# A change to a kernel

A Trainium2 kernel in raw Bass. Each change is traced through the code before it is run; then its result is given, and at the end why.

## The inputs

The reference program's inputs, by name, type and shape:

~~~text
L0_attn_hidden_states: float32 [1, 1024, 512]
L0_attn_W_in: float32 [2048, 512]
L0_attn_conv_w: float32 [1024, 4]
L0_attn_conv_b: float32 [1024]
L0_attn_Wx: float32 [64, 1024]
L0_attn_dt_ln_w: float32 [32]
L0_attn_b_ln_w: float32 [16]
L0_attn_c_ln_w: float32 [16]
L0_attn_Wdt: float32 [1024, 32]
L0_attn_dt_bias: float32 [1024]
L0_attn_A: float32 [1024, 16]
L0_attn_D_param: float32 [1024]
L0_attn_W_out: float32 [512, 1024]
L0_ffn_weight: float32 [512, 512]
L0_ffn_lora_A: float32 [8, 512, 16]
L0_ffn_lora_B: float32 [8, 16, 512]
L0_ffn_gw1: float32 [32, 512]
L0_ffn_gb1: float32 [32]
L0_ffn_ln_gamma: float32 [32]
L0_ffn_ln_beta: float32 [32]
L0_ffn_gw2: float32 [8, 32]
L0_ffn_gb2: float32 [8]
L0_c: float32 [1, 512]
L0_wmod: float32 [512, 3072]
~~~

## The kernel

This version passes the check below. Parts that the changes do not touch are left out, as marked.

~~~python
from contextlib import ExitStack
import concourse.bass as bass
from concourse import mybir
F32 = mybir.dt.float32
U32 = mybir.dt.uint32
ALU = mybir.AluOpType
ACT = mybir.ActivationFunctionType
AX_X = mybir.AxisListType.X
P = 128
T = 1024
H = 512
D = 1024
NS = 16
R = 32
KW = 4
NE, TOPK, ER, GH = 8, 2, 16, 32
# ... lines 17 to 19 left out
TC = 256
CHUNKS = T // TC
TT = TC // P
NT = T // P
KH = H // P
KD = D // P
PAIRS = KD // 2
UNITS = CHUNKS * NS
SLOTS = NS
SIDE = 4
N_DRIVE, N_DECAY, N_BREP = 3, 2, 2
NB = 2
XW = R + 2 * NS
CW, CB, DP, AC = 0, KD * KW, KD * KW + KD, KD * KW + 2 * KD
DCOLS = AC + NS * KD
# ... lines 35 to 54 stand in the diff
    return {n: (i % SIDE, i // SIDE + 1) for i, n in enumerate(names)}
def adaln_block(nc, x, w_in_u, w_in_g, dcols_d, w_x, w_dt, w_out, w_ffn, lora_a, lora_b, gw1, gw2,
                rows_d, c_d, w_mod, ident_d, iota_d, out):
    jobs = plan_jobs()
    b_scratch = nc.dram_tensor("b_scratch", (CHUNKS, NS, TC), F32, kind="Internal").ap()
    x2_scratch = nc.dram_tensor("x2_scratch", (T, H), F32, kind="Internal").ap()
    with ExitStack() as ctx:
# ... lines 62 to 65 left out
        wu = sb("wu", [P, KH, D])
        wg = sb("wg", [P, KH, D])
        wo = sb("wo", [P, KD, H])
# ... lines 69 to 71 left out
        wx = sb("wx", [P, KD, XW])
# ... lines 73 to 84 left out
        big = sb("big", [P, 6, KD * TC])
        wmod = big[:, :, :].rearrange("p a b -> p (a b)").rearrange("p (k n) -> p k n", k=KH)
        drive = [big[:, i, :].rearrange("p (d t) -> p d t", d=KD) for i in range(N_DRIVE)]
        acc = big[:, 3, :].rearrange("p (t d) -> p t d", t=TT)
        decay = [big[:, 4 + i, :].rearrange("p (d t) -> p d t", d=KD) for i in range(N_DECAY)]
# ... lines 90 to 93 left out
        xin = sb("xin", [P, TT, H])
        xn = sb("xn", [P, TT, H])
        hT = [sb(f"hT{i}", [P, KH, TC]) for i in range(2)]
        upre = [sb(f"upre{i}", [P, 2, KW - 1 + TC]) for i in range(2)]
        halo = sb("halo", [P, KD, KW - 1])
        xh = sb("xh", [P, KD, TC])
        u = [sb(f"u{i}", [P, KD, TC]) for i in range(2)]
        ssT = upre[0][0:XW, 0, 0:TC]
        bT = upre[1][0:R + NS, 0, 0:TC]
        ghT = upre[1][0:GH, 1, 0:TC]
# ... lines 104 to 108 left out
        delta = sb("delta", [P, KD, TC])
        du = sb("du", [P, KD, TC])
        brep = [sb(f"brep{i}", [P, NB, TC]) for i in range(N_BREP)]
        carry = sb("carry", [P, NS, KD])
        inj = [sb(f"inj{i}", [P, NS, KD]) for i in range(2)]
        stat = sb("stat", [P, TT, 6])
        mv = sb("mv", [P, TT, 2])
        rstd = sb("rstd", [P, TT, 1])
        mhalf = sb("mhalf", [P, 8])
        xres = sb("xres", [P, TT, H])
        gth = [sb(f"gth{i}", [P, 2, TC]) for i in range(2)]
        h2T = sb("h2T", [P, KH, TC])
        tmp = gth[0][:].rearrange("p i t -> p (i t)")
# ... lines 122 to 125 left out
        gh = sb("gh", [P, TT, GH])
# ... lines 127 to 139 left out
        stT = [ctx.enter_context(nc.psum_tensor(f"stT{i}", [P, KD * P], F32)) for i in range(2)]
        bank_ready = [sem(f"bank_ready{i}") for i in range(SIDE)]
        bank_free = [sem(f"bank_free{i}") for i in range(SIDE)]
        loads = ["c", "consts", "wm0", "wm1", "wm2", "wu", "wx", "wg", "wo", "wf", "small", "lora"]
        loaded = {n: sem(f"ld_{n}") for n in loads}
        n_load = {}
        xin_loaded, xres_loaded = sem("xin_loaded"), sem("xres_loaded")
# ... lines 147 to 153 left out
        var_ready, rstd_ready, xn_ready, xin_used = sem("var_ready"), sem("rstd_ready"), sem("xn_ready"), sem("xin_used")
        hT_ready, taps_ready, conv_done, halo_saved = sem("hT_ready"), sem("taps_ready"), sem("conv_done"), sem("halo_saved")
        tanh_ready, u_ready = sem("tanh_ready"), sem("u_ready")
        ssT_ready, ms_ready, rinv_ready, ssn_ready = sem("ssT_ready"), sem("ms_ready"), sem("rinv_ready"), sem("ssn_ready")
# ... lines 158 to 162 left out
        gth_ready, z_ready = sem("gth_ready"), sem("z_ready")
        x2_ready = sem("x2_ready")
        h2T_ready, x2m_ready = sem("h2T_ready"), sem("x2m_ready")
        gvar_ready, grstd_ready, gh_ready = sem("gvar_ready"), sem("grstd_ready"), sem("gh_ready")
# ... lines 167 to 169 left out
        def psum(name):
            return side[jobs[name][0]]
        def wait_job(eng, name):
            bank, nth = jobs[name]
            eng.wait_ge(bank_ready[bank], nth)
# ... lines 175 to 184 left out
            eng.wait_ge(loaded[name], 16 * n_load[name])
        def xn_front(c):
            return TT * (c + 1 + max(0, c - 2))
        def xn_back(c):
            return TT * (min(c + 3, CHUNKS) + c + 1)
        def slots():
# ... lines 191 to 200 stand in the diff
        block = ctx.enter_context(nc.Block())
        @block.sync
        def _(sp):
            def load(group, dst, src):
                n_load[group] = n_load.get(group, 0) + 1
                sp.dma_start(dst, src).then_inc(loaded[group], 16)
            load("c", ccol[:, 0, :], c_d)
            load("wm0", wmod[:, :, 0:1024], w_mod[:, :, 0:1024])
            xt = x.rearrange("(c t p) h -> c p t h", p=P, t=TT)
            sp.dma_start(xin[:], xt[0]).then_inc(xin_loaded, 16)
            load("consts", ident[:], ident_d)
            load("consts", iota[:], iota_d)
            load("consts", dcols[:], dcols_d)
            load("consts", rows[:], rows_d.broadcast_to([P, ROWS]))
            load("wu", wu[:], w_in_u)
            load("wx", wx[:], w_x)
            load("wx", wdt[:], w_dt)
# ... lines 218 to 231 stand in the diff
                if g % NB == 0 and 0 <= g < UNITS:
                    j = g // NB
                    if g % NS == 0:
                        sp.wait_ge(b_stored, 16 * (g // NS + 1))
                    if j >= N_BREP:
                        sp.wait_ge(drive_ready, NB * (j - N_BREP) + NB)
                    cc, n = g // NS, g % NS
                    src = b_scratch[cc:cc + 1, n:n + NB, :].broadcast_to([P, NB, TC])
                    sp.dma_start(brep[j % N_BREP][:], src).then_inc(brep_loaded[j % N_BREP], 16)
                if c == -1 and slot == 15:
                    load("wg", wg[:], w_in_g)
                    load("wo", wo[:], w_out)
                    load("wf", wf[:], w_ffn)
                    load("small", wg1[:], gw1)
# ... lines 246 to 252 stand in the diff
            sp.wait_ge(x2_stored, 16 * CHUNKS)
            sp.wait_ge(turned, TT * UNITS)
            sp.wait_ge(carried, UNITS - NS)
            sp.dma_start(x2r[:], x2_scratch.rearrange("(t p) h -> p t h", p=P)).then_inc(x2_back, 16)
            for t in range(NT):
                sp.wait_ge(fin_ready, t + 1)
                sp.dma_start(out[t * P:(t + 1) * P, :], fin[:, t % 4, :]).then_inc(out_stored[t % 4], 16)
            for i in range(4):
                sp.wait_ge(out_stored[i], 16 * NT // 4)
        @block.tensor
        def _(pe):
            def begin(name):
                bank, nth = jobs[name]
                if nth > 1:
                    pe.wait_ge(bank_free[bank], nth - 1)
                return side[bank]
            def end(name, ins):
                ins.then_inc(bank_ready[jobs[name][0]], 1)
            def mod_row(r):
                ps = begin(f"mod{r}")
                wait_load(pe, f"wm{r // 2}")
                for k in range(KH):
                    last = pe.matmul(ps[:, :], cbc[:, k, :], wmod[:, k, r * H:(r + 1) * H],
                                     start=(k == 0), stop=(k == KH - 1))
                end(f"mod{r}", last)
            def mod_cols(name, n_rows):
                ps = begin(name)
                pe.wait_ge(mrow_ready, n_rows)
                for i in range(2):
                    for k in range(KH):
                        last = pe.matmul(ps[:, i * KH + k:i * KH + k + 1], mrow[0:1, i, k * P:(k + 1) * P],
                                         ones[0:1, 0:1], start=True, stop=True)
                end(name, last)
            def turn_tokens(job, src):
                for j in range(2):
                    ps = begin(job(j))
                    for k in range(2):
                        for t in range(TT):
                            f = (2 * j + k) * P
                            last = pe.transpose(ps[:, k * TC + t * P:k * TC + (t + 1) * P],
                                                src[:, t, f:f + P], ident[:])
                    end(job(j), last)
            def project_pair(name, weights, q, rhs):
                ps = begin(name)
                for i in range(2):
                    d0 = (2 * q + i) * P
                    for k in range(KH):
# ... lines 300 to 333 stand in the diff
                        for i in range(2):
                            d0 = (2 * q + i) * P
# ... lines 336 to 343 stand in the diff
                        for i in range(2):
                            for t in range(TT):
                                d0 = (2 * q + i) * P
# ... lines 347 to 369 stand in the diff
                    wait_load(pe, "lora")
                    for t in range(TT):
                        for k in range(KH):
# ... lines 373 to 399 stand in the diff
                        last = pe.matmul(ps[:, t * NE:(t + 1) * NE], ghT[:, t * P:(t + 1) * P], wg2[:, :],
                                         start=True, stop=True)
                    end(f"gt.{c}", last)
            pe.wait_ge(consts_set, 1)
            wait_load(pe, "consts")
            pe.wait_ge(c_ready, 1)
            mod_row(SA)
            mod_row(CA)
            mod_cols("modA", 2)
# ... lines 409 to 418 stand in the diff
                    mod_cols("modB", 4)
                if 0 <= c < CHUNKS:
                    g = c * NS + slot
                    for t in range(TT):
                        k = TT * g + t
                        pe.wait_ge(scanned, g + 1)
                        if k >= 2:
                            pe.wait_ge(added, k - 1)
                        for d in range(KD):
                            last = pe.transpose(stT[k % 2][:, d * P:(d + 1) * P],
                                                drive[g % N_DRIVE][:, d, t * P:(t + 1) * P], ident[:])
                        last.then_inc(turned, 1)
            ps = begin("count")
            pe.wait_ge(hot_ready, 1)
            for t in range(NT):
                last = pe.matmul(ps[:, 0:TOPK * NE], ones[:], hot[:, t, :, :].rearrange("p k e -> p (k e)"),
                                 start=(t == 0), stop=(t == NT - 1))
            end("count", last)
            pe.wait_ge(lw_ready, 1)
            for j in range(2):
                ps = begin(f"lwT{j}")
                for i in range(NT // 2):
                    last = pe.transpose(ps[:, i * P:(i + 1) * P], lw[:, j * NT // 2 + i, :], ident[:])
                end(f"lwT{j}", last)
            for t in range(NT):
                ps = begin(f"lo{t}")
                pe.wait_ge(lwT_ready, t // (NT // 2) + 1)
                end(f"lo{t}", pe.matmul(ps[:, :], lwT[:, t, :], wlb[:, :], start=True, stop=True))
        @block.scalar
        def _(act):
            def evacuate_norm(job, dst, shift, ready):
                for j in range(2):
                    wait_job(act, job(j))
                    for i in range(2):
                        k = 2 * j + i
                        ins = act.activation(dst[:, k, :], psum(job(j))[:, i * TC:(i + 1) * TC], ACT.Identity,
                                             bias=mcol[:, shift, k:k + 1], scale=mcol[:, shift + 1, k:k + 1])
# ... lines 456 to 469 stand in the diff
                    wait_job(act, name)
                    if c >= 1 and q == 1:
                        act.wait_ge(b_stored, 16 * c)
                    if 4 * c + q >= 2:
                        act.wait_ge(conv_done, 4 * c + q - 1)
                        act.wait_ge(halo_saved, 4 * c + q - 1)
                    act.activation(upre[q % 2][:, :, KW - 1:], psum(name)[:, :].rearrange("p (i t) -> p i t", i=2),
                                   ACT.Copy).then_inc(taps_ready, 1)
                    for i in range(2):
                        d = 2 * q + i
                        ins = act.activation(xh[:, d, :], psum(name)[:, i * TC:(i + 1) * TC], ACT.Identity,
                                             bias=dcols[:, CB + d:CB + d + 1],
                                             scale=dcols[:, CW + d * KW + KW - 1:CW + d * KW + KW])
# ... lines 483 to 500 stand in the diff
                        act.wait_ge(b_stored, 16 * c)
                    act.activation(dtT[0:R, :], psum(name)[0:R, 0:TC], ACT.Copy).then_inc(dtT_ready, 1)
                    act.activation(bT[R:R + NS, :], psum(name)[R:R + NS, 0:TC], ACT.Copy).then_inc(bT_ready, 1)
# ... lines 504 to 510 stand in the diff
                        wait_job(act, f"dt{q}.{c}")
                        ins = act.activation(log[:, q * 512:(q + 1) * 512], psum(f"dt{q}.{c}")[:, :], ACT.Abs)
                        ins.then_inc(act_chain, 1)
                    act.wait_ge(act_chain, 5 * c + 4)
# ... lines 515 to 543 stand in the diff
                    act.sem_inc(free(f"ghT.{c}"), 1)
            wait_load(act, "c")
            act.activation(ccol[:, 1, :], ccol[:, 0, :], ACT.Tanh, scale=0.5).then_inc(c_tanh, 1)
            def mod_row_out(r, i, n):
                wait_job(act, f"mod{r}")
                act.activation(mrow[0:1, i, :], psum(f"mod{r}")[0:1, :], ACT.Copy,
                               ).then_inc(mrow_ready, 1)
                act.wait_ge(mrow_ready, n)
                act.sem_inc(free(f"mod{r}"), 1)
# ... lines 553 to 562 stand in the diff
                    mod_row_out(CBM, 1, 4)
                g = c * NS + slot + 2
                if 0 <= g < UNITS:
                    cc, n = g // NS, g % NS
                    if g == 0:
                        act.wait_ge(consts_set, 2)
                    if n == 0:
                        act.wait_ge(delta_ready, PAIRS * (cc + 1))
                    if g >= N_DECAY:
                        act.wait_ge(scanned, g - N_DECAY + 1)
                    for d in range(KD):
# ... lines 574 to 579 stand in the diff
            for j in range(2):
                wait_job(act, f"lwT{j}")
                half = NT // 2
                act.activation(lwT[:, j * half:(j + 1) * half, :].rearrange("p t n -> p (t n)"),
                               psum(f"lwT{j}")[:, :], ACT.Copy).then_inc(lwT_ready, 1)
                act.wait_ge(lwT_ready, j + 1)
                act.sem_inc(free(f"lwT{j}"), 1)
        @block.gpsimd
        def _(pool):
            chain = Chain(pool, pool_chain)
            pool.memset(mhalf[:], -0.5)
            chain(pool.memset(halo[:], 0.0))
# ... lines 592 to 617 stand in the diff
                    pool.wait_ge(u_ready, 2 * (c + 2))
                    pool.tensor_tensor(du[:], delta[:], u[(c + 1) % 2][:], ALU.mult).then_inc(du_ready, 1)
                g = c * NS + slot + 2
                if 0 <= g < UNITS:
                    j = g // NB
# ... lines 623 to 629 left out
                    pool.wait_ge(brep_loaded[j % N_BREP], 16 * (j // N_BREP + 1))
                    if g >= N_DRIVE:
                        pool.wait_ge(turned, TT * (g - N_DRIVE + 1))
                        if g - N_DRIVE < UNITS - NS:
                            pool.wait_ge(carried, g - N_DRIVE + 1)
# ... lines 635 to 640 stand in the diff
            state = {"var": 0}
            def norm_stats(src):
                for t in range(TT):
                    ins = dve.bn_stats(stat[:, t, :], src[:, t, :])
                chain(ins)
# ... lines 646 to 648 left out
                dve.tensor_scalar(rstd[:], mv[:, :, 1:2], LN_EPS, None, ALU.add).then_inc(var_ready, 1)
                state["var"] += 1
            def normalise(src):
                dve.wait_ge(rstd_ready, state["var"])
                for t in range(TT):
# ... lines 654 to 671 stand in the diff
                    for tap in range(KW - 1):
                        for i in range(2):
                            d = 2 * q + i
                            ins = dve.scalar_tensor_tensor(
                                out=xh[:, d, :], in0=pre[:, i, tap:tap + TC],
# ... lines 677 to 681 left out
                            chain(ins)
                    d = 2 * q + 1
                    chain(ins)
                    dve.scalar_tensor_tensor(
                        out=xh[:, d, :], in0=pre[:, 1, KW - 2:KW - 2 + TC],
# ... lines 687 to 700 stand in the diff
                    dve.sem_inc(free(name), 1)
                    chain(dve.tensor_tensor(sq[:], ss[:], ss[:], ALU.mult))
                    dve.tensor_reduce(rinv[:, :, 0], sq[:, :, 0:R], AX_X, ALU.add)
                    chain(dve.tensor_reduce(rinv[:, :, 1:3],
                                            sq[:, :, R:].rearrange("p t (g n) -> p t g n", n=NS), AX_X, ALU.add))
# ... lines 706 to 711 stand in the diff
                            ins = dve.scalar_tensor_tensor(
# ... lines 713 to 719 stand in the diff
                    for q in range(PAIRS):
                        ins = dve.scalar_tensor_tensor(
                            out=delta[:, 2 * q:2 * q + 2, :].rearrange("p d t -> p (d t)"),
                            in0=psum(f"dt{q}.{c}")[:, :], scalar=0.0,
                            in1=xh[:, 2 * q:2 * q + 2, :].rearrange("p d t -> p (d t)"),
                            op0=ALU.max, op1=ALU.add)
                        ins.then_inc(delta_ready, 1)
                    for q in range(PAIRS):
                        dve.wait_ge(delta_ready, PAIRS * c + q + 1)
                        dve.sem_inc(free(f"dt{q}.{c}"), 1)
                    if c >= 1:
# ... lines 731 to 739 stand in the diff
                            d = 2 * q + i
                            ins = dve.scalar_tensor_tensor(
                                out=uc[:, d, :], in0=uc[:, d, :], scalar=dcols[:, DP + d:DP + d + 1],
                                in1=psum(f"y{q}.{c}")[:, i * TC:(i + 1) * TC], op0=ALU.mult, op1=ALU.add)
                            if i == 0:
# ... lines 745 to 752 stand in the diff
                                                       op0=ALU.add, op1=ALU.mult))
                        dve.sem_inc(free(f"g{q}.{c}"), 1)
# ... lines 755 to 762 stand in the diff
                        dve.wait_ge(xres_loaded, 16 * (c + 1))
# ... lines 764 to 776 stand in the diff
                                            psum(name)[:, 0:TT * GH].rearrange("p (t n) -> p t n", t=TT), ALU.add))
                    dve.sem_inc(free(name), 1)
                    for t in range(TT):
                        ins = dve.bn_stats(stat2[:, t, :], gh[:, t, :])
                    chain(ins)
                    for t in range(TT):
# ... lines 783 to 788 stand in the diff
                                                ALU.subtract, ALU.mult)
                    chain(ins)
                    chain(dve.tensor_tensor(gh[:], gh[:], rows[:, None, R_GAM:R_GAM + GH].broadcast_to([P, TT, GH]),
                                            ALU.mult))
# ... lines 793 to 800 stand in the diff
                        dve.wait_ge(x2m_ready, TT * c + t)
# ... lines 802 to 808 stand in the diff
                                            psum(name)[:, 0:TT * NE].rearrange("p (t n) -> p t n", t=TT), ALU.add))
                    dve.sem_inc(free(name), 1)
                    for t in range(TT):
                        ins = dve.max(topv[:, TT * c + t, :], gates[:, t, :])
                    chain(ins)
# ... lines 814 to 816 left out
            def keep_last(g):
                if g < UNITS - NS:
# ... lines 819 to 821 left out
            def scan(g):
                dve.wait_ge(decay_ready, g + 1)
                dve.wait_ge(drive_ready, g + 1)
                v = drive[g % N_DRIVE]
                if g >= NS:
                    chain(dve.tensor_tensor(v[:, :, 0:1], v[:, :, 0:1],
                                            inj[g // NS % 2][:, g % NS, :].rearrange("p (d o) -> p d o", o=1), ALU.add))
                flat = v.rearrange("p d t -> p (d t)")
                dve.tensor_tensor_scan(flat, decay[g % N_DECAY].rearrange("p d t -> p (d t)"), flat, 0.0,
                                       ALU.mult, ALU.add).then_inc(scanned, 1)
# ... lines 832 to 846 left out
            def gate_row(r, dst):
                wait_job(dve, f"mod{r}")
                ps = psum(f"mod{r}")
                chain(dve.tensor_scalar(dst[:], ps[:, :], 0.0, 2.0, ALU.is_ge, ALU.mult))
                chain(dve.tensor_scalar(dst[:], dst[:], -1.0, None, ALU.add))
                chain(dve.tensor_scalar(tmp, ps[:, :], -1.0, None, ALU.mult))
                chain(dve.scalar_tensor_tensor(out=tmp, in0=ps[:, :], scalar=0.25, in1=tmp,
# ... lines 854 to 856 left out
            def mod_cols(name, i, n_ready):
                wait_job(dve, name)
                chain(dve.tensor_copy(mcol[:, i, :], psum(name)[:, 0:KH]))
                chain(dve.tensor_scalar(mcol[:, i + 1, :], psum(name)[:, KH:2 * KH], 1.0, None, ALU.add))
# ... lines 861 to 874 left out
            for c, slot in slots():
                g = c * NS + slot
                if 0 < g <= UNITS:
                    if slot == 0 and g < UNITS:
                        keep_last(g - 1)
# ... lines 880 to 895 stand in the diff
                    add_states(g - 1)
            chain(dve.tensor_copy(idx[:], topi[:, :, 0:TOPK]))
            dve.tensor_tensor(hot[:].rearrange("p t k e -> p (t k) e"),
                              idx[:].rearrange("p t (k o) -> p (t k) o", o=1).broadcast_to([P, NT * TOPK, NE]),
                              iota[:, None, :].broadcast_to([P, NT * TOPK, NE]), ALU.is_equal).then_inc(hot_ready, 1)
# ... lines 901 to 911 left out
            chain(dve.tensor_scalar(allowed[:].rearrange("p k e -> p (k e)"), psum("count")[:, 0:TOPK * NE],
# ... lines 913 to 919 left out
            dve.wait_ge(lt_ready, CHUNKS)
# ... lines 921 to 926 left out
            for t in range(NT):
# ... lines 928 to 931 left out
                chain(dve.tensor_tensor(fin[:, t % 4, :], gbr[:], psum(name)[:, :], ALU.mult))
                dve.sem_inc(free(name), 1)
                dve.tensor_tensor(fin[:, t % 4, :], fin[:, t % 4, :], x2r[:, t, :], ALU.add).then_inc(fin_ready, 1)
def kernel(**inputs):
# ... lines 936 to 941 left out
    def cols(v):
        return v.reshape(KD, P, -1).transpose(1, 0, 2).reshape(P, -1)
    w_in = a["L0_attn_W_in"].T
    a_cols = a["L0_attn_A"].reshape(KD, P, NS).transpose(1, 2, 0).reshape(P, -1)
# ... lines 946 to 976 left out
~~~

## The check

Each version is built for the chip and then run in the instruction-level simulator with its race detector on. The run must end, and the outputs must be finite and agree with the reference within bounds. A version can fail by a data race, a semaphore race, a deadlock, NaN or inf, wrong values, a read of memory that it has not written, or a refusal by the build. The simulator fills memory that was never written with NaN and refuses most reads of bytes that still belong to an earlier tile. The race detector takes semaphore waits and drains, with what follows from them, as order. Queue order serves between TensorE's matmuls and transposes, except in the row-tile case below; on another engine it does not order a compute instruction's write after an earlier compute instruction's read, whatever the distance. It also counts as data races, when nothing orders them, two engines on one PSUM bank and 32-partition quadrant, reads included; two matmuls from different row tiles of one tiling mode into one bank and quadrant; and two Pool instructions in which different Q7 cores both read or both write the same 16 partitions, the cores being counted from each operand's start partition. A wait on an engine's compute instruction covers its earlier compute instructions. Most reads of SBUF or PSUM bytes last written under another tensor's name are refused, padding included.

## Change 1, to the kernel above

~~~diff
--- before.py
+++ after.py
@@ -35,20 +35,31 @@
 R_LN, R_GB1, R_GAM, R_BET, R_GB2 = 0, XW, XW + GH, XW + 2 * GH, XW + 3 * GH
 ROWS = R_GB2 + NE
 SA, CA, GA, SB, CBM, GB = range(6)
-def front_slot(slot):
-    return {4: ["lnT0", "lnT1"], 5: ["u0"], 6: ["u1"], 7: ["u2"], 8: ["u3"], 10: ["xp"], 11: ["xpT"],
-            12: ["dbT"], 13: ["dt0", "dt1", "dt2", "dt3"]}.get(slot, [])
-def back_slot(slot):
-    return {1: ["y0", "y1", "y2", "y3"], 2: ["g0", "g1"], 3: ["g2", "g3"], 4: ["o0"], 5: ["o1"],
-            8: ["l2T0", "l2T1"], 9: ["gh", "la"], 10: ["m0"], 11: ["m1", "ghT"], 12: ["gt"]}.get(slot, [])
+TENSOR_STAGES = {
+    1: ["b:y", "b:g0"], 2: ["b:g1", "b:g2"], 3: ["b:g3", "f:lnT"], 4: ["f:u0", "f:u1"], 5: ["f:u2", "b:oa0"],
+    6: ["f:u3", "b:ob0"], 7: ["b:oa1", "b:ob1"], 9: ["f:xp"], 10: ["f:xpT", "b:l2T"], 11: ["b:gh", "b:m0"],
+    12: ["b:m1"], 13: ["f:dbT", "f:dt"], 14: ["b:la", "b:ghT"], 15: ["b:gt"]}
+SCALAR_STAGES = {
+    2: ["b:g0"], 3: ["b:g1", "b:g2", "f:lnT"], 4: ["b:g3", "f:u0", "f:u1"], 5: ["f:u2"], 6: ["f:u3"],
+    8: ["f:tanh"], 9: ["f:xp"], 10: ["b:l2T"], 13: ["f:dbT", "f:log"], 14: ["b:la", "b:ghT"], 15: ["f:first"]}
+VECTOR_STAGES = {
+    0: ["f:stats"], 1: ["f:norm", "b:skip"], 2: ["b:z0"], 3: ["b:z1", "b:z2"], 4: ["b:z3"],
+    5: ["f:conv0", "f:conv1"], 6: ["f:conv2"], 7: ["f:conv3", "b:o0"], 8: ["b:o1", "b:stats", "f:silu"],
+    9: ["b:norm"], 11: ["f:rms", "b:gate1"], 12: ["f:rmsn", "b:m0"], 13: ["b:gate2", "b:m1"],
+    14: ["f:delta"], 15: ["b:top"]}
+POOL_STAGES = {0: ["f:rstd"], 8: ["b:rstd"], 11: ["f:rms"], 12: ["b:rgate"]}
+SCALAR_STAGES_FIRST = (13,)
+JOBS_OF = {"y": ["y0", "y1", "y2", "y3"], "lnT": ["lnT0", "lnT1"], "l2T": ["l2T0", "l2T1"], "oa0": ["o0"], "ob0": [],
+           "oa1": ["o1"], "ob1": [], "dt": ["dt0", "dt1", "dt2", "dt3"]}
 def plan_jobs():
     names = ["mod0", "mod1", "modA"]
     for c in range(-1, CHUNKS + 1):
         for slot in range(SLOTS):
-            if c > 0:
-                names += [f"{j}.{c - 1}" for j in back_slot(slot)]
-            if c + 1 < CHUNKS:
-                names += [f"{j}.{c + 1}" for j in front_slot(slot)]
+            for stage in TENSOR_STAGES.get(slot, []):
+                part, stage = stage.split(":")
+                of = c + 1 if part == "f" else c - 1
+                if 0 <= of < CHUNKS:
+                    names += [f"{j}.{of}" for j in JOBS_OF.get(stage, [stage])]
             if c == -1 and slot == 8:
                 names += ["mod2", "mod3", "mod4", "mod5", "modB"]
     names += ["count"] + [f"lwT{j}" for j in range(2)] + [f"lo{t}" for t in range(NT)]
@@ -191,10 +202,13 @@
             for c in range(-1, CHUNKS + 1):
                 for slot in range(SLOTS):
                     yield c, slot
-        def in_front(c):
-            return c + 1 < CHUNKS
-        def in_back(c):
-            return c > 0
+        def stages(table, c, slot, front, back):
+            for stage in table.get(slot, []):
+                part, stage = stage.split(":")
+                if part == "f" and c + 1 < CHUNKS:
+                    front(c + 1, stage)
+                if part == "b" and c >= 1:
+                    back(c - 1, stage)
         def wait_mod_done(eng):
             for r in range(2, 6):
                 wait_job(eng, f"mod{r}")
@@ -218,14 +232,14 @@
             load("wm1", wmod[:, :, 1024:2048], w_mod[:, :, 1024:2048])
             load("wm2", wmod[:, :, 2048:3072], w_mod[:, :, 2048:3072])
             for c, slot in slots():
-                if in_front(c) and slot == 0 and c >= 0:
-                    sp.wait_ge(xin_used, c + 1)
-                    sp.dma_start(xin[:], xt[c + 1]).then_inc(xin_loaded, 16)
-                if in_back(c) and slot == 0:
+                if c + 2 < CHUNKS and slot == 4:
+                    sp.wait_ge(xin_used, c + 2)
+                    sp.dma_start(xin[:], xt[c + 2]).then_inc(xin_loaded, 16)
+                if c >= 1 and slot == 0:
                     if c >= 2:
                         sp.wait_ge(x2_stored, 16 * (c - 1))
                     sp.dma_start(xres[:], xt[c - 1]).then_inc(xres_loaded, 16)
-                if in_front(c) and slot == 12:
+                if c + 1 < CHUNKS and slot == 13:
                     sp.wait_ge(bT_ready, c + 2)
                     sp.dma_start(b_scratch[c + 1], bT[R:R + NS, :]).then_inc(b_stored, 16)
                 g = c * NS + slot + 2
@@ -246,7 +260,7 @@
                     load("small", wg2[:], gw2)
                     load("lora", wla[:], lora_a)
                     load("lora", wlb[:], lora_b)
-                if in_back(c) and slot == 12:
+                if c >= 1 and slot == 14:
                     sp.wait_ge(x2m_ready, TT * c)
                     sp.dma_start(x2_scratch.rearrange("(c t p) h -> c p t h", p=P, t=TT)[c - 1],
                                  xres[:]).then_inc(x2_stored, 16)
@@ -300,34 +314,34 @@
                         last = pe.matmul(ps[:, i * TC:(i + 1) * TC], weights[:, k, d0:d0 + P], rhs[:, k, :],
                                          start=(k == 0), stop=(k == KH - 1))
                 end(name, last)
-            def front(c, slot):
-                if slot == 4:
+            def front(c, stage):
+                if stage == "lnT":
                     pe.wait_ge(xn_ready, xn_front(c))
                     turn_tokens(lambda j: f"lnT{j}.{c}", xn)
-                if 5 <= slot <= 8:
+                if stage[0] == "u":
                     pe.wait_ge(hT_ready, KH * (c + 1))
-                    project_pair(f"u{slot - 5}.{c}", wu, slot - 5, hT[c % 2])
-                if slot == 10:
+                    project_pair(f"{stage}.{c}", wu, int(stage[1]), hT[c % 2])
+                if stage == "xp":
                     ps = begin(f"xp.{c}")
                     pe.wait_ge(u_ready, 2 * (c + 1))
                     for k in range(KD):
                         last = pe.matmul(ps[0:XW, 0:TC], wx[:, k, :], u[c % 2][:, k, :],
                                          start=(k == 0), stop=(k == KD - 1))
                     end(f"xp.{c}", last)
-                if slot == 11:
+                if stage == "xpT":
                     ps = begin(f"xpT.{c}")
                     pe.wait_ge(ssT_ready, c + 1)
                     for t in range(TT):
                         last = pe.transpose(ps[:, t * XW:(t + 1) * XW], ssT[:, t * P:(t + 1) * P],
                                             ident[0:XW, 0:XW])
                     end(f"xpT.{c}", last)
-                if slot == 12:
+                if stage == "dbT":
                     ps = begin(f"dbT.{c}")
                     pe.wait_ge(ssn_ready, c + 1)
                     for t in range(TT):
                         last = pe.transpose(ps[0:R + NS, t * P:(t + 1) * P], ssn[c % 2][:, t, 0:R + NS], ident[:])
                     end(f"dbT.{c}", last)
-                if slot == 13:
+                if stage == "dt":
                     pe.wait_ge(dtT_ready, c + 1)
                     for q in range(PAIRS):
                         ps = begin(f"dt{q}.{c}")
@@ -336,8 +350,8 @@
                             last = pe.matmul(ps[:, i * TC:(i + 1) * TC], wdt[:, d0:d0 + P], dtT[:, :],
                                              start=True, stop=True)
                         end(f"dt{q}.{c}", last)
-            def back(c, slot):
-                if slot == 1:
+            def back(c, stage):
+                if stage == "y":
                     pe.wait_ge(added, TT * NS * (c + 1))
                     for q in range(PAIRS):
                         ps = begin(f"y{q}.{c}")
@@ -347,23 +361,23 @@
                                 last = pe.transpose(ps[:, i * TC + t * P:i * TC + (t + 1) * P],
                                                     acc[:, t, d0:d0 + P], ident[:])
                         end(f"y{q}.{c}", last)
-                if slot in (2, 3):
+                if stage in ("g0", "g1", "g2", "g3"):
                     wait_load(pe, "wg")
-                    for q in (2 * slot - 4, 2 * slot - 3):
-                        project_pair(f"g{q}.{c}", wg, q, hT[c % 2])
-                if slot in (4, 5):
-                    t = slot - 4
-                    ps = begin(f"o{t}.{c}")
+                    project_pair(f"{stage}.{c}", wg, int(stage[1]), hT[c % 2])
+                if stage[0] == "o":
+                    t, first = int(stage[2]), stage[1] == "a"
+                    ps = begin(f"o{t}.{c}") if first else psum(f"o{t}.{c}")
                     wait_load(pe, "wo")
                     pe.wait_ge(z_ready, PAIRS * (c + 1))
-                    for k in range(KD):
+                    for k in range(KD)[:KD // 2] if first else range(KD)[KD // 2:]:
                         last = pe.matmul(ps[:, :], u[c % 2][:, k, t * P:(t + 1) * P], wo[:, k, :],
                                          start=(k == 0), stop=(k == KD - 1))
-                    end(f"o{t}.{c}", last)
-                if slot == 8:
+                    if not first:
+                        end(f"o{t}.{c}", last)
+                if stage == "l2T":
                     pe.wait_ge(xn_ready, xn_back(c))
                     turn_tokens(lambda j: f"l2T{j}.{c}", xn)
-                if slot == 9:
+                if stage == "gh":
                     ps = begin(f"gh.{c}")
                     pe.wait_ge(h2T_ready, KH * (c + 1))
                     wait_load(pe, "small")
@@ -373,27 +387,28 @@
                             last = pe.matmul(ps[:, t * GH:(t + 1) * GH], h2T[:, k, t * P:(t + 1) * P],
                                              wg1[:, k, :], start=(k == 0), stop=(k == KH - 1))
                     end(f"gh.{c}", last)
+                if stage == "la":
                     ps = begin(f"la.{c}")
                     for t in range(TT):
                         for k in range(KH):
                             last = pe.matmul(ps[:, t * P:(t + 1) * P], h2T[:, k, t * P:(t + 1) * P],
                                              wla[:, k, :], start=(k == 0), stop=(k == KH - 1))
                     end(f"la.{c}", last)
-                if slot in (10, 11):
-                    t = slot - 10
+                if stage in ("m0", "m1"):
+                    t = int(stage[1])
                     ps = begin(f"m{t}.{c}")
                     wait_load(pe, "wf")
                     for k in range(KH):
                         last = pe.matmul(ps[:, :], h2T[:, k, t * P:(t + 1) * P], wf[:, k, :],
                                          start=(k == 0), stop=(k == KH - 1))
                     end(f"m{t}.{c}", last)
-                if slot == 11:
+                if stage == "ghT":
                     ps = begin(f"ghT.{c}")
                     pe.wait_ge(gh_ready, c + 1)
                     for t in range(TT):
                         last = pe.transpose(ps[0:GH, t * P:(t + 1) * P], gh[:, t, :], ident[:])
                     end(f"ghT.{c}", last)
-                if slot == 12:
+                if stage == "gt":
                     ps = begin(f"gt.{c}")
                     pe.wait_ge(ghT_ready, c + 1)
                     for t in range(TT):
@@ -409,10 +424,7 @@
             wait_load(pe, "wu")
             wait_load(pe, "wx")
             for c, slot in slots():
-                if in_back(c):
-                    back(c - 1, slot)
-                if in_front(c):
-                    front(c + 1, slot)
+                stages(TENSOR_STAGES, c, slot, front, back)
                 if c == -1 and slot == 8:
                     for r in (GA, SB, CBM, GB):
                         mod_row(r)
@@ -456,14 +468,14 @@
                         ins.then_inc(ready, 1)
                     act.wait_ge(ready, evacuate_norm.n + 2 * j + 2)
                     act.sem_inc(free(job(j)), 1)
-            def front(c, slot):
-                if slot == 4:
+            def front(c, stage):
+                if stage == "lnT":
                     if c == 0:
                         act.wait_ge(mcol_ready, 1)
                     evacuate_norm.n = KH * c
                     evacuate_norm(lambda j: f"lnT{j}.{c}", hT[c % 2], 0, hT_ready)
-                if 5 <= slot <= 8:
-                    q = slot - 5
+                if stage[0] == "u":
+                    q = int(stage[1])
                     name = f"u{q}.{c}"
                     if c == 0 and q == 0:
                         act.wait_ge(c_ready, 2)
@@ -483,18 +495,20 @@
                         ins.then_inc(taps_ready, 1)
                     act.wait_ge(taps_ready, 3 * (4 * c + q + 1))
                     act.sem_inc(free(name), 1)
-                if slot == 9:
+                if stage == "tanh":
                     act.wait_ge(conv_done, 4 * (c + 1))
+                    if c >= 2:
+                        wait_job(act, f"o1.{c - 2}")
                     for j in range(2):
                         act.activation(u[c % 2][:, 4 * j:4 * j + 4, :], xh[:, 4 * j:4 * j + 4, :],
                                        ACT.Tanh).then_inc(tanh_ready, 1)
-                if slot == 10:
+                if stage == "xp":
                     wait_job(act, f"xp.{c}")
                     act.wait_ge(halo_saved, 4 * (c + 1))
                     act.activation(ssT[:, :], psum(f"xp.{c}")[0:XW, 0:TC], ACT.Copy).then_inc(ssT_ready, 1)
                     act.wait_ge(ssT_ready, c + 1)
                     act.sem_inc(free(f"xp.{c}"), 1)
-                if slot == 12:
+                if stage == "dbT":
                     name = f"dbT.{c}"
                     wait_job(act, name)
                     if c >= 1:
@@ -504,7 +518,7 @@
                     act.wait_ge(dtT_ready, c + 1)
                     act.wait_ge(bT_ready, c + 1)
                     act.sem_inc(free(name), 1)
-                if slot == 13:
+                if stage == "log":
                     act.wait_ge(u_ready, 2 * (c + 1))
                     log = xh[:, :, :].rearrange("p d t -> p (d t)")
                     for q in range(PAIRS):
@@ -515,29 +529,29 @@
                     act.activation(log, log, ACT.Exp, scale=-1.0).then_inc(act_chain, 1)
                     act.wait_ge(act_chain, 5 * c + 5)
                     act.activation(log, log, ACT.Ln, bias=1.0).then_inc(log_ready, 1)
-                if slot == 15 and c >= 1:
+                if stage == "first" and c >= 1:
                     act.wait_ge(first_ready, c)
                     act.activation(inj[c % 2][:], inj[c % 2][:], ACT.Exp).then_inc(first_exp, 1)
-            def back(c, slot):
-                if slot in (2, 3):
-                    for q in (2 * slot - 4, 2 * slot - 3):
-                        wait_job(act, f"g{q}.{c}")
-                        if 4 * c + q >= 2:
-                            act.wait_ge(z_ready, 4 * c + q - 1)
-                        act.activation(gth[q % 2][:].rearrange("p i t -> p (i t)"), psum(f"g{q}.{c}")[:, :],
-                                       ACT.Tanh, scale=0.5).then_inc(gth_ready, 1)
-                if slot == 8:
+            def back(c, stage):
+                if stage in ("g0", "g1", "g2", "g3"):
+                    q = int(stage[1])
+                    wait_job(act, f"g{q}.{c}")
+                    if 4 * c + q >= 2:
+                        act.wait_ge(z_ready, 4 * c + q - 1)
+                    act.activation(gth[q % 2][:].rearrange("p i t -> p (i t)"), psum(f"g{q}.{c}")[:, :],
+                                   ACT.Tanh, scale=0.5).then_inc(gth_ready, 1)
+                if stage == "l2T":
                     if c == 0:
                         act.wait_ge(mcol_ready, 2)
                     evacuate_norm.n = KH * c
                     evacuate_norm(lambda j: f"l2T{j}.{c}", h2T, 2, h2T_ready)
-                if slot == 9:
+                if stage == "la":
                     wait_job(act, f"la.{c}")
                     act.activation(lt[:, TT * c:TT * c + TT, :].rearrange("p t n -> p (t n)"),
                                    psum(f"la.{c}")[:, 0:TT * P], ACT.Copy).then_inc(lt_ready, 1)
                     act.wait_ge(lt_ready, c + 1)
                     act.sem_inc(free(f"la.{c}"), 1)
-                if slot == 11:
+                if stage == "ghT":
                     wait_job(act, f"ghT.{c}")
                     act.activation(ghT[:, :], psum(f"ghT.{c}")[0:GH, 0:TC], ACT.Copy).then_inc(ghT_ready, 1)
                     act.wait_ge(ghT_ready, c + 1)
@@ -553,10 +567,8 @@
             mod_row_out(SA, 0, 1)
             mod_row_out(CA, 1, 2)
             for c, slot in slots():
-                if in_back(c):
-                    back(c - 1, slot)
-                if in_front(c):
-                    front(c + 1, slot)
+                if slot in SCALAR_STAGES_FIRST:
+                    stages(SCALAR_STAGES, c, slot, front, back)
                 if c == -1 and slot == 8:
                     act.wait_ge(mcol_ready, 1)
                     mod_row_out(SB, 0, 3)
@@ -574,6 +586,8 @@
                         ins = act.activation(decay[g % N_DECAY][:, d, 1:], delta[:, d, 1:], ACT.Exp,
                                              scale=dcols[:, AC + n * KD + d:AC + n * KD + d + 1])
                     ins.then_inc(decay_ready, 1)
+                if slot not in SCALAR_STAGES_FIRST:
+                    stages(SCALAR_STAGES, c, slot, front, back)
             act.wait_ge(diff_ready, 1)
             act.activation(ediff[:, :, 1:2], ediff[:, :, 0:1], ACT.Exp).then_inc(ediff_ready, 1)
             act.wait_ge(decay_ready, UNITS)
@@ -592,26 +606,30 @@
             chain(pool.memset(dtT[R:R + 1, :], 1.0))
             chain(pool.memset(ones[:], 1.0))
             pool.sem_inc(consts_set, 1)
-            n_var = 0
             def rsqrt(dst, src, n, done):
                 pool.tensor_tensor(dst, src, mhalf[:, 0:n].rearrange("p (t o) -> p t o", t=TT),
                                    ALU.pow).then_inc(done, 1)
-            for c, slot in slots():
-                if in_front(c) and slot == 3:
+            n_var = 0
+            def front(c, stage):
+                nonlocal n_var
+                if stage == "rstd":
                     n_var += 1
                     pool.wait_ge(var_ready, n_var)
                     rsqrt(rstd[:], rstd[:], TT, rstd_ready)
-                if in_front(c) and slot == 11:
-                    pool.wait_ge(ms_ready, c + 2)
+                if stage == "rms":
+                    pool.wait_ge(ms_ready, c + 1)
                     rsqrt(rinv[:], rinv[:], 3 * TT, rinv_ready)
-                if in_back(c) and slot == 6:
+            def back(c, stage):
+                nonlocal n_var
+                if stage == "rstd":
                     n_var += 1
                     pool.wait_ge(var_ready, n_var)
                     rsqrt(rstd[:], rstd[:], TT, rstd_ready)
-                if in_back(c) and slot == 10:
-                    pool.wait_ge(gvar_ready, c)
+                if stage == "rgate":
+                    pool.wait_ge(gvar_ready, c + 1)
                     rsqrt(rstd2[:], rstd2[:], TT, grstd_ready)
-                if in_front(c) and slot == 14:
+            for c, slot in slots():
+                if c + 1 < CHUNKS and slot == 14:
                     if c >= 0:
                         pool.wait_ge(drive_ready, NS * (c + 1))
                     pool.wait_ge(delta_ready, PAIRS * (c + 2))
@@ -635,6 +653,7 @@
                     pool.tensor_tensor(drive[g % N_DRIVE], du[:],
                                        brep[j % N_BREP][:, g % NB:g % NB + 1, :].broadcast_to([P, KD, TC]),
                                        ALU.mult).then_inc(drive_ready, 1)
+                stages(POOL_STAGES, c, slot, front, back)
         @block.vector
         def _(dve):
             chain = Chain(dve, dve_chain)
@@ -654,18 +673,19 @@
                     ins = dve.tensor_scalar(xn[:, t, :], src[:, t, :], mv[:, t, 0:1], rstd[:, t, :],
                                             ALU.subtract, ALU.mult)
                     ins.then_inc(xn_ready, 1)
-            def front(c, slot):
-                if slot == 3:
+            def front(c, stage):
+                if stage == "stats":
                     dve.wait_ge(xin_loaded, 16 * (c + 1))
                     norm_stats(xin)
+                if stage == "norm":
                     if c >= 1:
                         for j in range(2):
                             wait_job(dve, f"l2T{j}.{c - 3}" if c >= 3 else f"lnT{j}.{c - 1}")
                     normalise(xin)
                     dve.wait_ge(xn_ready, xn_front(c))
                     dve.sem_inc(xin_used, 1)
-                if 5 <= slot <= 8:
-                    q = slot - 5
+                if stage[:4] == "conv":
+                    q = int(stage[4])
                     pre = upre[q % 2]
                     dve.wait_ge(taps_ready, 3 * (4 * c + q + 1))
                     chain(dve.tensor_copy(pre[:, :, 0:KW - 1], halo[:, 2 * q:2 * q + 2, :]))
@@ -687,14 +707,14 @@
                         scalar=dcols[:, CW + d * KW + KW - 2:CW + d * KW + KW - 1],
                         in1=xh[:, d, :], op0=ALU.mult, op1=ALU.add).then_inc(conv_done, 1)
                     dve.tensor_copy(halo[:, 2 * q:2 * q + 2, :], pre[:, :, TC:TC + KW - 1]).then_inc(halo_saved, 1)
-                if slot == 9:
+                if stage == "silu":
                     for j in range(2):
                         dve.wait_ge(tanh_ready, 2 * c + j + 1)
                         s = slice(4 * j, 4 * j + 4)
                         flat = lambda a: a[:, s, :].rearrange("p d t -> p (d t)")
                         dve.scalar_tensor_tensor(out=flat(u[c % 2]), in0=flat(u[c % 2]), scalar=1.0,
                                                  in1=flat(xh), op0=ALU.add, op1=ALU.mult).then_inc(u_ready, 1)
-                if slot == 11:
+                if stage == "rms":
                     name = f"xpT.{c}"
                     wait_job(dve, name)
                     chain(dve.tensor_copy(ss[:].rearrange("p t n -> p (t n)"), psum(name)[:, 0:TT * XW]))
@@ -706,6 +726,7 @@
                     dve.tensor_scalar(rinv[:, :, 0], rinv[:, :, 0], 1.0 / R, RMS_EPS, ALU.mult, ALU.add)
                     chain(dve.tensor_scalar(rinv[:, :, 1:3], rinv[:, :, 1:3], 1.0 / NS, RMS_EPS, ALU.mult, ALU.add))
                     dve.sem_inc(ms_ready, 1)
+                if stage == "rmsn":
                     dve.wait_ge(rinv_ready, c + 1)
                     for t in range(TT):
                         for g, (a, b) in enumerate(((0, R), (R, R + NS), (R + NS, XW))):
@@ -713,7 +734,7 @@
                                 out=ssn[c % 2][:, t, a:b], in0=ss[:, t, a:b], scalar=rinv[:, t, g:g + 1],
                                 in1=rows[:, R_LN + a:R_LN + b], op0=ALU.mult, op1=ALU.mult)
                     ins.then_inc(ssn_ready, 1)
-                if slot == 14:
+                if stage == "delta":
                     dve.wait_ge(log_ready, c + 1)
                     if c >= 1:
                         dve.wait_ge(decay_ready, NS * c)
@@ -731,9 +752,9 @@
                         dve.tensor_tensor(inj[c % 2][:], dcols[:, AC:AC + NS * KD].rearrange("p (n d) -> p n d", n=NS),
                                           delta[:, :, 0:1].rearrange("p d o -> p o d").broadcast_to([P, NS, KD]),
                                           ALU.mult).then_inc(first_ready, 1)
-            def back(c, slot):
+            def back(c, stage):
                 uc = u[c % 2]
-                if slot == 1:
+                if stage == "skip":
                     for q in range(PAIRS):
                         wait_job(dve, f"y{q}.{c}")
                         for i in range(2):
@@ -745,8 +766,8 @@
                                 continue
                         chain(ins)
                         dve.sem_inc(free(f"y{q}.{c}"), 1)
-                if slot in (2, 3):
-                    for q in (2 * slot - 4, 2 * slot - 3):
+                if stage[0] == "z":
+                    for q in (int(stage[1]),):
                         dve.wait_ge(gth_ready, 4 * c + q + 1)
                         g2 = gth[q % 2][:].rearrange("p i t -> p (i t)")
                         chain(dve.scalar_tensor_tensor(out=g2, in0=g2, scalar=1.0, in1=psum(f"g{q}.{c}")[:, :],
@@ -755,8 +776,8 @@
                         z = uc[:, 2 * q:2 * q + 2, :].rearrange("p i t -> p (i t)")
                         dve.scalar_tensor_tensor(out=z, in0=g2, scalar=0.5, in1=z,
                                                  op0=ALU.mult, op1=ALU.mult).then_inc(z_ready, 1)
-                if slot in (5, 6):
-                    t = slot - 5
+                if stage in ("o0", "o1"):
+                    t = int(stage[1])
                     name = f"o{t}.{c}"
                     wait_job(dve, name)
                     if t == 0:
@@ -764,13 +785,13 @@
                     chain(dve.tensor_tensor(tmp, gar[:], psum(name)[:, :], ALU.mult))
                     dve.sem_inc(free(name), 1)
                     chain(dve.tensor_tensor(xres[:, t, :], xres[:, t, :], tmp, ALU.add))
-                if slot == 6:
+                if stage == "stats":
                     norm_stats(xres)
-                if slot == 7:
+                if stage == "norm":
                     for j in range(2):
                         wait_job(dve, f"lnT{j}.{c + 2}" if c + 2 < CHUNKS else f"l2T{j}.{c - 1}")
                     normalise(xres)
-                if slot == 10:
+                if stage == "gate1":
                     name = f"gh.{c}"
                     wait_job(dve, name)
                     chain(dve.tensor_tensor(gh[:], rows[:, None, R_GB1:R_GB1 + GH].broadcast_to([P, TT, GH]),
@@ -783,6 +804,7 @@
                         ins = dve.bn_aggr(mv2[:, t, :], stat2[:, t, :])
                     chain(ins)
                     dve.tensor_scalar(rstd2[:], mv2[:, :, 1:2], LN_EPS, None, ALU.add).then_inc(gvar_ready, 1)
+                if stage == "gate2":
                     dve.wait_ge(grstd_ready, c + 1)
                     for t in range(TT):
                         ins = dve.tensor_scalar(gh[:, t, :], gh[:, t, :], mv2[:, t, 0:1], rstd2[:, t, :],
@@ -793,8 +815,8 @@
                     chain(dve.tensor_tensor(gh[:], gh[:], rows[:, None, R_BET:R_BET + GH].broadcast_to([P, TT, GH]),
                                             ALU.add))
                     dve.tensor_scalar(gh[:], gh[:], 0.0, None, ALU.max).then_inc(gh_ready, 1)
-                if slot in (11, 12):
-                    t = slot - 11
+                if stage in ("m0", "m1"):
+                    t = int(stage[1])
                     name = f"m{t}.{c}"
                     wait_job(dve, name)
                     if t > 0:
@@ -802,7 +824,7 @@
                     chain(dve.tensor_tensor(tmp, gbr[:], psum(name)[:, :], ALU.mult))
                     dve.sem_inc(free(name), 1)
                     dve.tensor_tensor(xres[:, t, :], xres[:, t, :], tmp, ALU.add).then_inc(x2m_ready, 1)
-                if slot == 13:
+                if stage == "top":
                     name = f"gt.{c}"
                     wait_job(dve, name)
                     chain(dve.tensor_tensor(gates[:], rows[:, None, R_GB2:R_GB2 + NE].broadcast_to([P, TT, NE]),
@@ -880,16 +902,13 @@
                         dve.wait_ge(carried, NS * c)
                         dve.wait_ge(first_exp, c)
                         chain(dve.tensor_tensor(inj[c % 2][:], inj[c % 2][:], carry[:], ALU.mult))
-                if in_back(c):
-                    back(c - 1, slot)
-                if in_front(c):
-                    front(c + 1, slot)
+                if 0 <= g < UNITS:
+                    scan(g)
+                stages(VECTOR_STAGES, c, slot, front, back)
                 if c == -1 and slot == 8:
                     gate_row(GA, gar)
                     gate_row(GB, gbr)
                     mod_cols("modB", 2, 2)
-                if 0 <= g < UNITS:
-                    scan(g)
                 if 0 < g <= UNITS:
                     if not (slot == 0 and g < UNITS):
                         keep_last(g - 1)
~~~

### Trace

1. Hunks, in order.
- Tables replace `front_slot`/`back_slot`; `plan_jobs` reads `TENSOR_STAGES`/`JOBS_OF`. Touches all four side banks.
- `stages()` replaces `in_front`/`in_back`.
- sync: `xin` prefetch to slot 4 (chunk c+2), `b_scratch` store to 13, `x2_scratch` store to 14.
- PE: stage names; o0/o1 split into a/b halves; `la` separated from `gh`.
- ACT: stages after decay except in slot 13; `tanh` gains `wait_job(act, f"o1.{c - 2}")`; g, `la`, `ghT` moved.
- Pool: stages after the drive product.
- DVE: `scan(g)` before the stages; stats/norm, rms/rmsn and gate1/gate2 split.

2. Does PE's order match `plan_jobs`? Both walk the same table. `"ob0": []` adds no job, and PE uses `psum(...)` there without `begin`. A full iteration has 31 jobs: y0-3, g0-3, lnT0-1, u0-3, o0, u3 placed between o0 and o1, xp, xpT, l2T0-1, gh, m0, m1, dbT, dt0-3, la, ghT, gt. At c=-1 slot 8, mod2..mod5, modB match GA, SB, CBM, GB. The orders agree.

3. Each `begin` waits on the job four back. Middle trip (c=1 or 2):
- g0 needs y0 (DVE slot 1); g1, g2, g3 need y1..y3.
- lnT0 needs g0 (z0, slot 2); lnT1 needs g1 (z1, DVE slot 3).
- u0 needs g2 (z2, slot 3); u1 needs g3 (z3, slot 4).
- u2, o0 need lnT0, lnT1; u3 needs u0; o1 needs u1.
- xp: u2; xpT: o0 (slot 7); l2T0: u3; l2T1: o1 (slot 8).
- gh: xp; m0: xpT (rms, slot 11); m1, dbT: l2T0, l2T1.
- dt0: gh; dt1: m0 (slot 12); dt2: m1 (DVE slot 13); dt3: dbT (ACT slot 13).
- la, ghT, gt: dt0..dt2 (delta, slot 14); the next y0: dt3.

4. Can the same-slot frees close a cycle? Slot 3: ACT order is g1, g2, lnT, so z1 obtains its tanh before ACT waits for lnT. Slot 4: ACT does g3 before u0 and u1, so z3 frees the bank u1 needs. Slot 11: DVE does rms before gate1, so PE gets m0's bank after issuing gh. Slot 13: ACT waits for dt2, which waits for DVE m1; DVE first needs decay for slot 13's unit, issued by ACT at slot 11, and `grstd_ready` from Pool slot 12. Acyclic.

5. Scan and transposes. At slot g PE waits `scanned >= g+1` and `added >= 2g-1`, then 2g; DVE supplies these in slot g after stages. PE issues its stages before those transposes, so DVE stages needing PE's same slot (y, gh) are served. Decay for g+2 waits `scanned >= g+1`, the first act of DVE's slot. Holds for g=0, 20 and 63.

6. Pool now does drive first: at slot g it waits `carried >= g`, which DVE gives after its stages in that slot. Does a DVE stage need Pool's same-slot stage? rstd 0 → norm 1; rstd 8 → norm 9; rms 11 → rmsn 12; rgate 12 → gate2 13. Each consumer is one slot later. At 14, `du` needs `delta_ready` but stands before the drive product and DVE's delta does not need it.

7. First trip, c=-1 slot 8: ACT emits SB and CBM rows before `tanh`, while DVE waits for tanh in silu before `gate_row(GA)`. The row outputs need mod3 and mod4, whose banks u1 and u2 were freed by ACT; only modB needs GA's bank, and ACT does not wait for modB there. No circle.

8. Same-parity buffers: hT of chunk c+1 overwrites chunk c-1's. PE's slot 3 is g3, then lnT; ACT writes only after the lnT jobs, which cover g3. For u, tanh at slot 8 waits `o1.{c - 2}`, whose end follows all o0/o1 matmuls; PE waited `z_ready` for all four z, covering DVE's u accesses. That new line closes it.

9. Does splitting o0 spoil accumulation? `start=(k == 0)` falls in half a, `stop` in half b. Between them PE writes stT and u3's bank. The Trainium skill's PSUM page says a first matmul clears bits of its own 2 KiB bank only, so the open sum survives. DVE waits for `end`, in half b. The slices give k=0..3 and 4..7.

10. Views of upre. ssT at slot 9 waits `halo_saved`. ghT uses `upre[1][0:GH, 1, ...]`, bT the row with index 0: disjoint, so writing ghT at 14 does not meet the bT store. The next u1 write waits `b_stored` and u1's PE job, later than gt in PE's queue.

11. tmp is gth[0]. DVE m1 uses it in slot 13; ACT's next g0 tanh writes it at slot 2. PE's g0 waits y0's free, after the chained skip instruction on DVE, so m1's read is covered. Within an iteration o0 moves to slot 7, after z2 consumed gth[0].

12. xn counts. Iteration 2: front 3 waits `xn_ready >= xn_front(3)=2*5=10`: fronts 0-3 and back 0, five normalisations. Back 1 at slot 9: `xn_back(1)=2*(4+2)=12`, six. PE's waits before overwriting: f=3 waits `l2T.0`, iteration 1; back at c=3 waits `l2T.1`. All earlier. The `var` counters alternate the same way on DVE and Pool.

13. sync. `xin_used >= c+2` at slot 4 comes from norm at slot 1, and that increment follows a wait on `xn_ready`, covering the statistics read. Store at slot 14 waits `x2m_ready >= 2c`, reached by m1 at 13; `xres` reload at next slot 0 waits `x2_stored`. The brep DMA for unit 0 at slot 14 waits `b_stored`, whose store is at 13.

14. `la` lost its adjacent waits: h2T and lora were waited on earlier in gh by the same PE queue. h2T's rewrite waits a later l2T job. xh as log is read by delta; ACT waits `delta_ready` before the next u0. delta's overwrite waits `decay_ready >= NS*c`; unit 15's decay is issued in slot 13, after log.

15. Split state: ss, rinv, mv2 and rstd2 now live one or two slots longer. The printed DVE writers of these do not intervene, but the declarations of ss, sq, stat2 are left out, so aliasing cannot be checked.

16. Last trips, c=3 and 4, back only: o0 needs g0, o1 g1, l2T g2/g3, gh o0, m0 o1, m1 l2T0, la l2T1, ghT gh, gt m0. All freed earlier; the next y0..y3 need m1, la, ghT, gt. `nonlocal n_var` finds its name in the enclosing engine function; stage prefixes `u`, `o`, `z` match no other stage of their tables.

17. Weighing: no fault follows from printed lines. The riskiest new access is ACT's tanh write to u while o0/o1, now later, still read it; `wait_job(act, f"o1.{c - 2}")` closes it. The version is expected to pass, with hidden aliases and a missed bank cycle the remaining doubt.

Verdict before the run: it passes the check (chance of passing: 82 in 100).

### Result

The version passed the check.

## Why change 1 passed

A near version failed with a data race:

~~~text
RaceCondition: Single-core race (core 0)
WRITE(u0) without proper synchronization with prior op READ(u0) which is PE instruction #625, but this WRITE is only synchronized with PE instructions through #624.
Prior Instruction I-999 :  PE Matmult wait:S[z_ready]>=4 out=[dt.float32@side1_set:[[512, 128], [1, 512]]] in=[dt.float32@wo_set:[[4096, 128], [1, 512]], dt.float32@u0_set+128:[[2048, 128], [1, 128]]] start_tensor_calc=True stop_tensor_calc=False tile_size=(128, 128) tile_position=(0, 0) 
[cut]
~~~

From that version to this one:

~~~diff
--- before.py
+++ after.py
@@ -498,4 +498,6 @@
                 if stage == "tanh":
                     act.wait_ge(conv_done, 4 * (c + 1))
+                    if c >= 2:
+                        wait_job(act, f"o1.{c - 2}")
                     for j in range(2):
                         act.activation(u[c % 2][:, 4 * j:4 * j + 4, :], xh[:, 4 * j:4 * j + 4, :],
~~~

The weak point is `u`, double-buffered by `u[c % 2]`. ACT's tanh for chunk 2 rewrites the buffer that chunk 0's output projection reads. The change moves those matmuls to slots 5 to 7 and tanh to slot 8.

In the kernel before, ACT did l2T at slot 8, ahead of tanh at slot 9. Its `wait_job(act, job(j))` on l2T, which PE queues after o1, covered the reads. Now l2T is at ACT slot 10, too late. The added `wait_job(act, f"o1.{c - 2}")` replaces that cover: o1 ends after every o0 and o1 matmul on PE.

The near version lacks only this wait. Its message names the read: `z_ready` at 4 means chunk 0, `u0_set+128` with `start_tensor_calc=True` means o1, k=0, its first matmul (#625). Order reached #624; counting PE's matmuls and transposes, that is the last state transpose of slot 6, which follows all of o0. ACT's decay at slot 8 waits on `scanned`, whose DVE scan follows DVE's wait for o0 and its `add_states(g - 1)`, which takes in those transposes, both at slot 7.

The deciding rule comes from the message and the check: a write needs a semaphore path from an earlier read on another engine, and slot numbers give none. The skill pages agree that engines run unsynchronised.

On a chip. No chip run of this version is shown, and a pass in the simulator leaves that open.

The trace in hindsight. The forecast was right, and step 8 decided it, with the same line that separates the near version.
Step 5, "the first act of DVE's slot", is false for units 16, 32 and 48, where `keep_last(g - 1)` and the `inj` multiply precede `scan(g)`. Its "DVE supplies these in slot g after stages" is also false for `scanned`: the scan stands before the stages. Its list "(y, gh)" is incomplete: gt, which DVE's `top` needs, also shares its slot, 15, with PE.
Step 6, "which DVE gives after its stages in that slot", is false at those same three units, where `keep_last` comes before the scan. Step 12's "PE's waits before overwriting" are DVE's waits on PE jobs, `wait_job(dve, ...)`.
None of these opens a cycle in the printed lines.
The 31 jobs, the four-back bank list and the `xn` counts 10 and 12 recount correctly. Step 15 rested on left-out declarations; the pass settles its aliasing doubt and the bank-cycle doubt for the simulator.

To carry over. When stages are moved between slots, list for each overwrite of a double buffer which earlier wait on the writing engine covered the last reader, and check that this wait still stands before the write. Here the l2T wait moved behind tanh and an explicit wait on o1 had to replace it.
